# A change to a kernel

A Trainium2 kernel in raw Bass. Each change is traced through the code before it is run; then its result is given, and at the end why.

## The inputs

From the reference program:

~~~python
kernel_name = 'mk_cond_seq_d2_seqx_r2_f8a922'
~~~

The reference program's inputs, by name, type and shape:

~~~text
x: float32 [2, 2048, 512]
cond_256: float32 [2, 128]
L0_cond_norm_w: float32 [512, 128]
L0_cond_up_w: float32 [4096, 512]
L0_cond_down_w: float32 [512, 2048]
L1_cond_Wd: float32 [128, 512]
L1_cond_bd: float32 [128]
L1_cond_Wu: float32 [512, 128]
L1_cond_bu: float32 [512]
L1_cond_Wdd: float32 [65536, 128]
L1_cond_bdd: float32 [65536]
L1_cond_Wdu: float32 [65536, 128]
L1_cond_bdu: float32 [65536]
~~~

## The kernel

This version passes the check below.

~~~python
from contextlib import ExitStack
import numpy as np
import concourse.bass as bass
from concourse import mybir
from concourse.alu_op_type import AluOpType as ALU
F32 = mybir.dt.float32
F16 = mybir.dt.float16
F8 = mybir.dt.float8e4
I32 = mybir.dt.int32
ACT = mybir.ActivationFunctionType
AX_X = mybir.AxisListType.X
AR = bass.bass_isa.ReduceOp
P = 128
B, S, D = 2, 2048, 512
FF = 2048
H = 128
BN = 128
TB = 512
WIDTHS = [TB] * (B * S // TB - 1) + [TB // 2] * 2
NB = len(WIDTHS)
FIRST = [sum(WIDTHS[:i]) for i in range(NB)]
BATCH = [t // S for t in FIRST]
KD = D // P
NP = FF // P
UW = 2 * P
QG = 4
EPS_RMS = 1e-6
EPS_QUANT = 1e-5
DELTA_SCALE = 0.1
ROUND = 1.5 * 2.0 ** 23
EXP_MASK = 0x7F800000
RSQRT_SEED = 0x5F3759DF
NEWTON = 3
U_EXP, X_EXP = 14, 9
NG_HALF = BN * D // (4 * 512)
NG = 2 * NG_HALF
STEPS = NB * NP
EARLY = 2
DW_FIRST, DW_LAST = 4, 82
ASSEMBLE = DW_LAST + 1
def groups_of_step(p):
    if not DW_FIRST <= p <= DW_LAST:
        return range(0)
    def before(q):
        q -= q % NP == NP - 1
        return EARLY + max(q - DW_FIRST, 0) * (NG - EARLY) // (DW_LAST + 1 - DW_FIRST)
    return range(before(p), before(p + 1))
PARKED = (0, 1, 2)
ADAPTER_STEP = {3: ASSEMBLE + 2, 0: 5 * NP + 12, 4: 6 * NP + 2, 5: 7 * NP + 2, 6: 8 * NP + 2}
BACK_STEP = {0: 5 * NP + 9, 2: 7 * NP + 6, 1: 8 * NP + 6}
TAIL = (2, 7), (1, 8)
ADAPTERS = list(ADAPTER_STEP) + list(TAIL[0] + TAIL[1])
TENANTS = [[("x", 0), ("x", 4), ("x", 8)],
           [("x", 1), ("x", 5), ("back", 2)],
           [("x", 2), ("x", 6), ("back", 1)],
           [("x", 3), ("back", 0), ("x", 7)]]
FIRST_IN = [1, 0, 0, 0]
def seat(kind, i):
    return next((slot, t.index((kind, i))) for slot, t in enumerate(TENANTS) if (kind, i) in t)
SQUARES = 8
GROUP_MAX = (3, 7, 14)
STAT_PAIR = 12
def aux_plan():
    def adapter(n):
        return [("mid", n)] + [("up", n, k) for k in range(KD)]
    uses = [("scale", 0), ("stat", 0), ("dw", 0), ("rs", 0), ("dw", 1)]
    for p in range(STEPS):
        i, j = divmod(p, NP)
        uses += [("dw", g) for g in groups_of_step(p)]
        if j == STAT_PAIR and i + 1 < NB:
            uses.append(("stat", i + 1))
        for n, step in ADAPTER_STEP.items():
            if p == step:
                uses += adapter(n)
        if j == NP - 2 and i + 1 < NB:
            uses.append(("rs", i + 1))
        if j == NP - 1 and i > 0:
            uses += [("y", i - 1, k) for k in range(KD)]
    for two in TAIL:
        uses += [("mid", n) for n in two] + [("up", n, k) for n in two for k in range(KD)]
    return {key: n for n, key in enumerate(uses)}
def build(nc, x, cond, norm_w, up_w, down_w, Wd, bd, Wu, bu, Wdd, bdd, Wdu, bdu, out):
    aux = aux_plan()
    aux_keys = list(aux)
    with ExitStack() as ctx:
        def sb(name, shape, dt=F32):
            return ctx.enter_context(nc.sbuf_tensor(name, shape, dt))
        def sem(name):
            return ctx.enter_context(nc.semaphore(name))
        u_hi = sb("u_hi", [P, NP, KD, UW], F16)
        u_lo = sb("u_lo", [P, NP, KD, UW], F16)
        wq = sb("wq", [P, NP, D], F8)
        x_sb = sb("x_sb", [P, 4, KD, TB])
        x_hi = sb("x_hi", [P, KD, TB], F16)
        x_lo = sb("x_lo", [P, KD, TB], F16)
        h_sb = sb("h_sb", [P, NP, TB])
        q_sb = sb("q_sb", [P, NP, TB], F16)
        w_ring = sb("w_ring", [P, 4, 1024])
        gelu = sb("gelu", [P, 2, TB])
        tmp = sb("tmp", [P, 2, TB])
        work = sb("work", [P, TB])
        stage = sb("stage", [P, 2, TB])
        l1_wd = sb("l1_wd", [P, B, KD, BN])
        l1_wu = sb("l1_wu", [P, B, D])
        yscale = sb("yscale", [P, TB])
        hmax = sb("hmax", [P, TB])
        hstep = sb("hstep", [P, TB])
        qscale = sb("qscale", [P, TB])
        ident = sb("ident", [P, P])
        ones = sb("ones", [P, 1])
        cond_sb = sb("cond_sb", [P, 32])
        bd_sb = sb("bd_sb", [P, 1])
        bu_sb = sb("bu_sb", [P, KD])
        cs = sb("cs", [P, KD, B])
        cs_max = sb("cs_max", [P, B])
        cs_all = sb("cs_all", [P, B])
        cs_pow = sb("cs_pow", [P, B])
        cs_mul = sb("cs_mul", [P, B])
        cs_x = sb("cs_x", [P, KD, B])
        um = sb("um", [P, NP])
        um_all = sb("um_all", [P, NP])
        um_pow = sb("um_pow", [P, NP])
        um_mul = sb("um_mul", [P, NP])
        unscale = sb("unscale", [P, B, NP])
        dabs = sb("dabs", [P, 8])
        dsum = sb("dsum", [P, 1])
        dsum_all = sb("dsum_all", [P, 1])
        wmean = sb("wmean", [P, 1])
        wmul = sb("wmul", [P, 1])
        ms = sb("ms", [P, KD])
        ms_half = sb("ms_half", [P, KD])
        rs = sb("rs", [P, 2, KD])
        rs_t = sb("rs_t", [P, KD])
        u_raw = q_sb[:, :, :].rearrange("p c t -> p (c t)").bitcast(F32).rearrange(
            "p (s k m) -> p s k m", s=4, k=KD)
        d_raw = x_sb[:, 3, :, :].rearrange("p (s c) t -> p s (c t)", s=2)
        norm_raw = stage[:, 0, :]
        up_ps = [ctx.enter_context(nc.psum_tensor(f"up_ps{n}", [P, TB], F32)) for n in range(4)]
        aux_ps = [ctx.enter_context(nc.psum_tensor(f"aux_ps{n}", [P, TB], F32)) for n in range(4)]
        def bank(*key):
            return aux_ps[aux[key] % 4]
        s_small = sem("s_small")
        s_u = [sem(f"s_u{n}") for n in range(4)]
        s_d = [sem(f"s_d{n}") for n in range(2)]
        s_w = [sem(f"s_w{n}") for n in range(4)]
        s_x = [sem(f"s_load_x{n}") for n in range(4)]
        s_x0 = [sem(f"s_load_first{k}") for k in range(KD)]
        s_move = [sem(f"s_move{n}") for n in range(2)]
        s_store = [sem(f"s_store{n}") for n in range(4)]
        s_last_store = sem("s_last_store")
        s_zero = sem("s_zero")
        s_const = sem("s_const")
        s_gate = sem("s_gate")
        s_val = sem("s_val")
        s_aux = sem("s_aux")
        s_last = sem("s_last")
        s_um = sem("s_um")
        s_uma = sem("s_uma")
        s_umul = sem("s_umul")
        s_uhi = sem("s_uhi")
        s_ulo = sem("s_ulo")
        s_table = sem("s_table")
        s_cs = sem("s_cs")
        s_cm = sem("s_cm")
        s_cma = sem("s_cma")
        s_ms = sem("s_ms")
        s_sq = sem("s_sq")
        s_sqr = sem("s_sqr")
        s_rs = sem("s_rs")
        s_xs = sem("s_xs")
        s_xhi = sem("s_xhi")
        s_xlo = sem("s_xlo")
        s_gelu = sem("s_gelu")
        s_h = sem("s_h")
        s_gm = sem("s_gm")
        s_m = sem("s_m")
        s_ma = sem("s_ma")
        s_qm = sem("s_qm")
        s_q = sem("s_q")
        s_y = sem("s_y")
        s_x1 = sem("s_x1")
        s_relu = sem("s_relu")
        s_out = sem("s_out")
        s_dabs = sem("s_dabs")
        s_dsum = sem("s_dsum")
        s_dsuma = sem("s_dsuma")
        s_wq = sem("s_wq")
        s_stage = sem("s_stage")
        s_l1w = sem("s_l1w")
        s_chain = sem("s_chain")
        def aux_ready(eng, *key):
            eng.wait_ge(s_aux, aux[key] + 1)
        def reader_done(key):
            kind, i = key[:2]
            def position(n):
                return ADAPTERS.index(n) if n in ADAPTERS else 0
            return {
                "scale": (s_cs, 1),
                "stat": (s_ms, i + 1),
                "rs": (s_xs, KD * (i + 1)),
                "dw": (s_stage, i + 1),
                "y": (s_x1, KD * i + key[-1] + 1),
                "mid": (s_relu, position(i) + 1),
                "up": (s_out, KD * position(i) + key[-1] + 1),
            }[kind]
        block = ctx.enter_context(nc.Block())
        def arrived(kind, i):
            slot, n = seat(kind, i)
            return s_x[slot], 16 * (n + 1 - FIRST_IN[slot])
        def left(kind, i):
            slot, n = seat(kind, i)
            return s_store[slot], 16 * (n + 1)
        def on_chip(kind, i):
            return x_sb[:, seat(kind, i)[0], :, 0:WIDTHS[i]]
        def in_dram(dram, i):
            return dram[:, :, FIRST[i]:FIRST[i] + WIDTHS[i]]
        @block.sync
        def _(sp):
            def load_u(j):
                if j >= 4:
                    sp.wait_ge(s_ulo, j - 3)
                sp.dma_start(u_raw[:, j % 4, :, :], up_w[j]).then_inc(s_u[j % 4], 16)
            def load_d(n):
                if 2 <= n < 10:
                    sp.wait_ge(s_dabs, n - 1)
                elif n >= 10:
                    sp.wait_ge(s_wq, n - 9)
                sp.dma_start(d_raw[:, n % 2, :], down_w[n % 8]).then_inc(s_d[n % 2], 16)
            def load_w(n):
                if n >= 4:
                    sp.wait_ge(s_aux, aux["dw", (n - 4) // 2] + 1)
                src = Wdd if n < NG else Wdu
                sp.dma_start(w_ring[:, n % 4, :], src[n % NG]).then_inc(s_w[n % 4], 16)
            def load(kind, i):
                slot, n = seat(kind, i)
                if n:
                    sp.wait_ge(*left(*TENANTS[slot][n - 1]))
                if (kind, i) == ("x", 3):
                    sp.wait_ge(s_wq, 8)
                if kind == "back":
                    sp.wait_ge(*left("x", i))
                    sp.dma_start(on_chip(kind, i), in_dram(out, i)).then_inc(s_x[slot], 16)
                else:
                    sp.dma_start(on_chip(kind, i), in_dram(x, i)).then_inc(s_x[slot], 16)
            def load_first():
                for k in range(KD):
                    sp.dma_start(on_chip("x", 0)[:, k, :], in_dram(x, 0)[:, k, :])\
                        .then_inc(s_x0[k], 16)
            def park(i):
                sp.wait_ge(s_x1, KD * (i + 1))
                sp.dma_start(in_dram(out, i), on_chip("x", i)).then_inc(left("x", i)[0], 16)
            def store(i):
                tenant = ("back" if i in PARKED else "x", i)
                sp.wait_ge(s_out, KD * (ADAPTERS.index(i) + 1))
                sp.dma_start(in_dram(out, i), on_chip(*tenant)).then_inc(left(*tenant)[0], 16)
            load_first()
            sp.dma_start(norm_raw, norm_w).then_inc(s_small, 16)
            sp.wait_ge(s_zero, 1)
            sp.dma_start(cond_sb[:, 0:B], cond).then_inc(s_small, 16)
            sp.dma_start(bd_sb[:, :], bd).then_inc(s_small, 16)
            sp.dma_start(bu_sb[:, :], bu).then_inc(s_small, 16)
            load_u(0)
            for n in range(2 * EARLY):
                load_w(n)
                if n == 1:
                    load_u(1)
            load_u(2)
            for g in groups_of_step(DW_FIRST):
                load_w(2 * g)
                load_w(2 * g + 1)
            for p in range(STEPS):
                i, j = divmod(p, NP)
                if i == 0 and j + 3 < NP:
                    load_u(j + 3)
                if i == 0 and j % 2 == 0:
                    load_d(j // 2)
                if i == 1 and j < 8:
                    load_d(8 + j)
                if p >= DW_FIRST:
                    for g in groups_of_step(p + 1):
                        load_w(2 * g)
                        load_w(2 * g + 1)
                if p == DW_LAST:
                    for n, parts in ((2 * NG, (Wd, bdd)), (2 * NG + 1, (Wu, bdu))):
                        sp.wait_ge(s_aux, aux["dw", (n - 4) // 2] + 1)
                        for c, part in enumerate(parts):
                            sp.dma_start(w_ring[:, n % 4, 512 * c:512 * c + 512], part)\
                                .then_inc(s_w[n % 4], 16)
                if j == 2 and i - 2 in PARKED:
                    park(i - 2)
                if j == 4 and i + 1 < NB:
                    load("x", i + 1)
                for n in ADAPTERS:
                    if p == ADAPTER_STEP.get(n, STEPS) + 3:
                        store(n)
                    if p == BACK_STEP.get(n):
                        load("back", n)
            for n in ADAPTERS[-4:-1]:
                store(n)
            n = ADAPTERS[-1]
            for k in range(KD):
                sp.wait_ge(s_out, KD * (NB - 1) + k + 1)
                sp.dma_start(in_dram(out, n)[:, k, :], on_chip("x", n)[:, k, :])\
                    .then_inc(s_last_store, 16)
            for slot, tenants in enumerate(TENANTS):
                if tenants[-1][1] == n:
                    sp.wait_ge(s_last_store, 16 * KD)
                else:
                    sp.wait_ge(*left(*tenants[-1]))
        @block.gpsimd
        def _(pool):
            pool.memset(ones[:, :], 1.0).then_inc(s_const, 1)
            pool.memset(ident[:, :], 1.0).then_inc(s_const, 1)
            pool.wait_ge(s_const, 2)
            pool.affine_select(out=ident[:, :], in_=ident[:, :], compare_op=ALU.is_equal, fill=0.0,
                               base=0, pattern=[[-1, P]], channel_multiplier=1).then_inc(s_const, 1)
            def all_u(j):
                pool.wait_ge(s_um, j + 1)
                pool.partition_all_reduce(um_all[:, j:j + 1], um[:, j:j + 1], P, AR.absmax)\
                    .then_inc(s_uma, 1)
            def all_h(i):
                w = WIDTHS[i]
                pool.wait_ge(s_m, i + 1)
                pool.partition_all_reduce(work[:, 0:w], hmax[:, 0:w], P, AR.absmax)\
                    .then_inc(s_ma, 1)
            pool.wait_ge(s_cm, 1)
            pool.partition_all_reduce(cs_all[:, :], cs_max[:, :], P, AR.absmax).then_inc(s_cma, 1)
            for j in range(NP):
                all_u(j)
            all_h(0)
            pool.wait_ge(s_dsum, 1)
            pool.partition_all_reduce(dsum_all[:, :], dsum[:, :], P, AR.add).then_inc(s_dsuma, 1)
            for i in range(1, NB):
                all_h(i)
        @block.scalar
        def _(act):
            def squares(i, ks):
                w = WIDTHS[i]
                for k in ks:
                    if i == 0:
                        act.wait_ge(s_x0[k], 16)
                    elif k == 0:
                        act.wait_ge(*arrived("x", i))
                    n = (KD - 1) * i + k - 1
                    if k == 0:
                        if i:
                            act.wait_ge(s_gm, 2 * (i - 1) + 1)
                        dst = work[:, 0:w]
                    else:
                        if k <= 2 and i:
                            act.wait_ge(s_xlo, KD * i)
                        if k > 2:
                            act.wait_ge(s_sqr, n - 1)
                        dst = tmp[:, k % 2, 0:w]
                    act.activation(dst, x_sb[:, i % 4, k, 0:w], ACT.Square).then_inc(s_sq, 1)
            def x_high(i):
                w = WIDTHS[i]
                if i:
                    act.wait_ge(s_val, NP * i)
                for k in range(KD):
                    act.wait_ge(s_xs, KD * i + k + 1)
                    act.activation(x_hi[:, k, 0:w], tmp[:, k % 2, 0:w], ACT.Copy)\
                        .then_inc(s_xhi, 1)
            def u_high(j):
                act.wait_ge(s_umul, 3 * j + 1)
                act.activation(u_hi[:, j, :, :], u_raw[:, j % 4, :, :], ACT.Copy,
                               scale=um_mul[:, j:j + 1]).then_inc(s_uhi, 1)
            def down_abs(n):
                act.wait_ge(s_d[n % 2], 16 * (n // 2 + 1))
                act.activation(d_raw[:, n % 2, :], d_raw[:, n % 2, :], ACT.Abs,
                               accum_out=dabs[:, n:n + 1]).then_inc(s_dabs, 1)
            def stage_group(g):
                aux_ready(act, "dw", g)
                if g >= 2:
                    act.wait_ge(s_move[g % 2], 16 * B * (g // 2))
                act.activation(stage[:, g % 2, :], bank("dw", g)[:, :], ACT.Copy)\
                    .then_inc(s_stage, 1)
                act.wait_ge(s_stage, g + 1)
                for b in range(B):
                    rows = stage[b:b + 97:32, g % 2, :]
                    if g < NG_HALF:
                        dst = l1_wd[g:g + 97:32, b, :, :].rearrange("q k n -> q (k n)")
                    else:
                        dst = l1_wu[g - NG_HALF:g - NG_HALF + 97:32, b, :]
                    act.dma_start(dst, rows).then_inc(s_move[g % 2], 16)
            def adapter_relu(n):
                a = ADAPTERS.index(n)
                aux_ready(act, "mid", n)
                if a >= 2:
                    aux_ready(act, "up", ADAPTERS[a - 2], KD - 1)
                w = WIDTHS[n]
                act.activation(stage[:, a % 2, 0:w], bank("mid", n)[:, 0:w], ACT.Relu,
                               bias=bd_sb[:, 0:1]).then_inc(s_relu, 1)
            act.wait_ge(s_const, 1)
            act.activation(ms_half[:, 0:1], ones[:, :], ACT.Gelu).then_inc(s_table, 1)
            squares(0, range(KD))
            u_high(0)
            x_high(0)
            u_high(1)
            for g in range(EARLY):
                stage_group(g)
            for p in range(STEPS):
                i, j = divmod(p, NP)
                if i == 0 and j + 2 < NP:
                    u_high(j + 2)
                act.wait_ge(s_gate, p + 1)
                if i == 0:
                    act.wait_ge(s_umul, 3 * (j + 1))
                if p >= 2:
                    act.wait_ge(s_h, p - 1)
                w = WIDTHS[i]
                act.activation(gelu[:, p % 2, 0:w], up_ps[2 * (p % 2)][:, 0:w], ACT.Gelu,
                               scale=unscale[:, BATCH[i], j:j + 1]).then_inc(s_gelu, 1)
                if i == 0 and j % 2 == 1:
                    down_abs(j // 2)
                if j > 0:
                    for g in groups_of_step(p - 1):
                        stage_group(g)
                if 0 <= j - SQUARES < KD - 1 and i + 1 < NB:
                    squares(i + 1, range(2) if j == SQUARES else (j - SQUARES + 1,))
                for n, step in ADAPTER_STEP.items():
                    if p == step + 1:
                        adapter_relu(n)
                if j == NP - 1 and i + 1 < NB:
                    x_high(i + 1)
                if j == NP - 1:
                    for g in groups_of_step(p):
                        stage_group(g)
            for n in ADAPTERS[-4:]:
                adapter_relu(n)
        @block.tensor
        def _(pe):
            def take(*key):
                n = aux[key]
                if n >= 4:
                    pe.wait_ge(*reader_done(aux_keys[n - 4]))
                return aux_ps[n % 4]
            def up_half(p, half, sem_):
                i, j = divmod(p, NP)
                ps = up_ps[2 * (p % 2) + (1 - half)]
                w = WIDTHS[i]
                cols = slice(P * half, P * half + P)
                for k in range(KD):
                    if j == 0 and half == 1:
                        pe.wait_ge(s_xhi, KD * i + k + 1)
                        pe.wait_ge(s_xlo, KD * i + k + 1)
                    whi, wlo = u_hi[:, j, k, cols], u_lo[:, j, k, cols]
                    xhi, xlo = x_hi[:, k, 0:w], x_lo[:, k, 0:w]
                    pe.matmul(ps[:, 0:w], whi, xhi, start=(k == 0), stop=False)
                    pe.matmul(ps[:, 0:w], whi, xlo, start=False, stop=False)
                    mm = pe.matmul(ps[:, 0:w], wlo, xhi, start=False, stop=(k == KD - 1))
                mm.then_inc(sem_, 1)
            def pair(p):
                if p < NP:
                    pe.wait_ge(s_uhi, p + 1)
                    pe.wait_ge(s_ulo, p + 1)
                if p >= 2:
                    pe.wait_ge(s_gelu, p - 1)
                up_half(p, 1, s_gate)
                if p >= 2:
                    pe.wait_ge(s_h, p - 1)
                up_half(p, 0, s_val)
            def adapter_group(g):
                ps = take("dw", g)
                for q in range(4):
                    n = 2 * g + q // 2
                    if q % 2 == 0:
                        pe.wait_ge(s_w[n % 4], 16 * (n // 4 + 1))
                    mm = pe.matmul(ps[32 * q:32 * q + 32, :], cond_sb[:, :],
                                   w_ring[:, n % 4, 512 * (q % 2):512 * (q % 2) + 512],
                                   start=True, stop=True)
                mm.then_inc(s_aux, 1)
            def stat(i):
                ps = take("stat", i)
                pe.wait_ge(s_sqr, (KD - 1) * (i + 1))
                for t in range(WIDTHS[i] // P):
                    mm = pe.matmul(ps[:, t:t + 1], work[:, P * t:P * t + P], ones[:, :],
                                   start=True, stop=True)
                mm.then_inc(s_aux, 1)
            def spread_rs(i):
                ps = take("rs", i)
                pe.wait_ge(s_rs, i + 1)
                for t in range(WIDTHS[i] // P):
                    mm = pe.transpose(ps[:, P * t:P * t + P],
                                      rs[:, i % 2, t:t + 1].to_broadcast([P, P]), ident[:, :])
                mm.then_inc(s_aux, 1)
            def down(i, k):
                ps = take("y", i, k)
                w = WIDTHS[i]
                if k == 0:
                    pe.wait_ge(s_q, NP * (i + 1))
                    pe.wait_ge(s_wq, 8)
                for c in range(NP):
                    mm = pe.matmul(ps[:, 0:w], wq[:, c, P * k:P * k + P], q_sb[:, c, 0:w],
                                   start=(c == 0), stop=(c == NP - 1))
                mm.then_inc(s_aux, 1)
            def last_down(i):
                w = WIDTHS[i]
                banks = up_ps
                for c in range(NP):
                    pe.wait_ge(s_q, NP * i + c + 1)
                    for k in range(KD):
                        mm = pe.matmul(banks[k][:, 0:w], wq[:, c, P * k:P * k + P],
                                       q_sb[:, c, 0:w],
                                       start=(c == 0), stop=(c == NP - 1))
                        if c == NP - 1:
                            mm.then_inc(s_last, 1)
            def adapter_mid(i):
                kind = "back" if i in PARKED else "x"
                ps = take("mid", i)
                w = WIDTHS[i]
                pe.wait_ge(s_l1w, 4)
                if kind == "back":
                    pe.wait_ge(*arrived(kind, i))
                for k in range(KD):
                    if kind == "x":
                        pe.wait_ge(s_x1, KD * i + k + 1)
                    mm = pe.matmul(ps[:, 0:w], l1_wd[:, BATCH[i], k, :], on_chip(kind, i)[:, k, :],
                                   start=(k == 0), stop=(k == KD - 1))
                mm.then_inc(s_aux, 1)
            def adapter_up(i):
                a = ADAPTERS.index(i)
                w = WIDTHS[i]
                pe.wait_ge(s_relu, a + 1)
                for k in range(KD):
                    ps = take("up", i, k)
                    pe.matmul(ps[:, 0:w], l1_wu[:, BATCH[i], P * k:P * k + P], stage[:, a % 2, 0:w],
                              start=True, stop=True).then_inc(s_aux, 1)
            pe.wait_ge(s_const, 3)
            pe.wait_ge(s_small, 64)
            ps = take("scale", 0)
            for k in range(KD):
                mm = pe.matmul(ps[:, B * k:B * k + B], norm_raw[:, P * k:P * k + P],
                               cond_sb[:, 0:B], start=True, stop=True)
            mm.then_inc(s_aux, 1)
            stat(0)
            adapter_group(0)
            spread_rs(0)
            adapter_group(1)
            for p in range(STEPS):
                i, j = divmod(p, NP)
                pair(p)
                for g in groups_of_step(p):
                    adapter_group(g)
                if j == STAT_PAIR and i + 1 < NB:
                    stat(i + 1)
                for n, step in ADAPTER_STEP.items():
                    if p == step:
                        adapter_mid(n)
                    if p == step + 1:
                        adapter_up(n)
                if j == NP - 2 and i + 1 < NB:
                    spread_rs(i + 1)
                if j == NP - 1:
                    if i > 0:
                        for k in range(KD):
                            down(i - 1, k)
            for two in TAIL:
                if two == TAIL[-1]:
                    last_down(NB - 1)
                for n in two:
                    adapter_mid(n)
                for n in two:
                    adapter_up(n)
        @block.vector
        def _(dve):
            links = [0]
            def link(ins):
                ins.then_inc(s_chain, 1)
                links[0] += 1
                dve.wait_ge(s_chain, links[0])
            def power_of_two(pow_, mul, top, exp, last):
                link(dve.tensor_scalar(mul, top, 1e-30, None, ALU.max))
                link(dve.tensor_scalar(pow_.bitcast(I32), mul.bitcast(I32), EXP_MASK, None,
                                       ALU.bitwise_and))
                ins = dve.tensor_scalar(mul.bitcast(I32), pow_.bitcast(I32), -1.0,
                                        float((254 + exp) * 2 ** 23), ALU.mult, ALU.add)
                last(ins)
            def u_max(j):
                dve.wait_ge(s_u[j % 4], 16 * (j // 4 + 1))
                dve.tensor_reduce(um[:, j:j + 1],
                                  u_raw[:, j % 4, :, :].rearrange("p k m -> p (k m)"), AX_X,
                                  ALU.max, apply_absolute_value=True).then_inc(s_um, 1)
            def u_scale(j):
                dve.wait_ge(s_uma, j + 1)
                power_of_two(um_pow[:, j:j + 1], um_mul[:, j:j + 1], um_all[:, j:j + 1], U_EXP,
                             lambda ins: ins.then_inc(s_umul, 1))
                for b in range(B):
                    dve.tensor_scalar(unscale[:, b, j:j + 1], um_pow[:, j:j + 1],
                                      2.0 ** -(U_EXP + X_EXP), cs_pow[:, b:b + 1],
                                      ALU.mult, ALU.mult).then_inc(s_umul, 1)
            def u_low(j):
                dve.wait_ge(s_uhi, j + 1)
                dve.wait_ge(s_umul, 3 * j + 1)
                flat = lambda t: t.rearrange("p k m -> p (k m)")
                dve.scalar_tensor_tensor(out=flat(u_lo[:, j, :, :]),
                                         in0=flat(u_raw[:, j % 4, :, :]),
                                         scalar=um_mul[:, j:j + 1], in1=flat(u_hi[:, j, :, :]),
                                         op0=ALU.mult, op1=ALU.subtract).then_inc(s_ulo, 1)
            def condition():
                aux_ready(dve, "scale", 0)
                ins = dve.tensor_scalar(cs[:, :, :].rearrange("p k b -> p (k b)"),
                                        bank("scale", 0)[:, 0:KD * B], 1.0, None, ALU.add)
                ins.then_inc(s_cs, 1)
                dve.wait_ge(s_cs, 1)
                dve.tensor_reduce(cs_max[:, :], cs[:, :, :].rearrange("p k b -> p b k"), AX_X,
                                  ALU.max, apply_absolute_value=True).then_inc(s_cm, 1)
            def condition_scale():
                dve.wait_ge(s_cma, 1)
                power_of_two(cs_pow[:, :], cs_mul[:, :], cs_all[:, :], X_EXP, link)
                for b in range(B):
                    link(dve.tensor_scalar(cs_x[:, :, b], cs[:, :, b], cs_mul[:, b:b + 1], None,
                                           ALU.mult))
            def add_squares(i, ks):
                for k in ks:
                    dve.wait_ge(s_sq, KD * i + k + 1)
                    n = (KD - 1) * i + k
                    if k > 1:
                        dve.wait_ge(s_sqr, n - 1)
                    w = WIDTHS[i]
                    dve.tensor_tensor(work[:, 0:w], work[:, 0:w], tmp[:, k % 2, 0:w], ALU.add)\
                        .then_inc(s_sqr, 1)
            def rsqrt(i):
                aux_ready(dve, "stat", i)
                w = WIDTHS[i] // P
                ins = dve.tensor_scalar(ms[:, 0:w], bank("stat", i)[:, 0:w], 1.0 / D, EPS_RMS,
                                        ALU.mult, ALU.add)
                ins.then_inc(s_ms, 1)
                dve.wait_ge(s_ms, i + 1)
                if i == 0:
                    dve.wait_ge(s_table, 1)
                a, half, t, y = ms[:, 0:w], ms_half[:, 0:w], rs_t[:, 0:w], rs[:, i % 2, 0:w]
                link(dve.tensor_scalar(half, a, -0.5, None, ALU.mult))
                link(dve.tensor_scalar(t.bitcast(I32), a.bitcast(I32), 1, None,
                                       ALU.logical_shift_right))
                link(dve.tensor_scalar(y.bitcast(I32), t.bitcast(I32), -1.0, float(RSQRT_SEED),
                                       ALU.mult, ALU.add))
                for n in range(NEWTON):
                    link(dve.tensor_tensor(t, y, y, ALU.mult))
                    link(dve.tensor_tensor(t, t, half, ALU.mult))
                    ins = dve.scalar_tensor_tensor(out=y, in0=t, scalar=1.5, in1=y,
                                                   op0=ALU.add, op1=ALU.mult)
                    if n < NEWTON - 1:
                        link(ins)
                ins.then_inc(s_rs, 1)
            def xs(i, k):
                w = WIDTHS[i]
                if k == 0:
                    aux_ready(dve, "rs", i)
                    dve.wait_ge(s_sqr, (KD - 1) * (i + 1))
                if k >= 2:
                    dve.wait_ge(s_xlo, KD * i + k - 1)
                dve.scalar_tensor_tensor(
                    out=tmp[:, k % 2, 0:w], in0=bank("rs", i)[:, 0:w],
                    scalar=cs_x[:, k, BATCH[i]:BATCH[i] + 1], in1=x_sb[:, i % 4, k, 0:w],
                    op0=ALU.mult, op1=ALU.mult).then_inc(s_xs, 1)
            def x_low(i, k):
                w = WIDTHS[i]
                dve.wait_ge(s_xhi, KD * i + k + 1)
                dve.wait_ge(s_xs, KD * i + k + 1)
                dve.tensor_tensor(x_lo[:, k, 0:w], tmp[:, k % 2, 0:w], x_hi[:, k, 0:w],
                                  ALU.subtract).then_inc(s_xlo, 1)
            def prepare(i):
                for k in range(KD):
                    x_low(i, k)
                    if k + 2 < KD:
                        xs(i, k + 2)
            def multiply(p):
                i, j = divmod(p, NP)
                dve.wait_ge(s_val, p + 1)
                dve.wait_ge(s_gelu, p + 1)
                if i == 0:
                    dve.wait_ge(s_umul, 3 * (j + 1))
                else:
                    dve.wait_ge(s_q, p + 1 - NP)
                w = WIDTHS[i]
                dve.scalar_tensor_tensor(out=h_sb[:, j, 0:w], in0=up_ps[2 * (p % 2) + 1][:, 0:w],
                                         scalar=unscale[:, BATCH[i], j:j + 1],
                                         in1=gelu[:, p % 2, 0:w], op0=ALU.mult, op1=ALU.mult)\
                    .then_inc(s_h, 1)
            def group_max(i, g):
                c = QG * g
                dve.wait_ge(s_h, NP * i + c + QG)
                w = WIDTHS[i]
                src = h_sb[:, c:c + QG, 0:w].rearrange("p c t -> p t c")
                if g == 0:
                    if i:
                        dve.wait_ge(s_ma, i)
                    link(dve.tensor_reduce(hmax[:, 0:w], src, AX_X, ALU.max,
                                           apply_absolute_value=True))
                    return
                if g == 2 and i + 1 < NB:
                    aux_ready(dve, "stat", i + 1)
                link(dve.tensor_reduce(work[:, 0:w], src, AX_X, ALU.max, apply_absolute_value=True))
                ins = dve.tensor_tensor(hmax[:, 0:w], hmax[:, 0:w], work[:, 0:w], ALU.max)
                if g == NP // QG - 1:
                    ins.then_inc(s_m, 1)
                else:
                    ins.then_inc(s_gm, 1)
                    dve.wait_ge(s_gm, 2 * i + g)
            def scales(i):
                w = WIDTHS[i]
                dve.wait_ge(s_ma, i + 1)
                link(dve.tensor_scalar(hstep[:, 0:w], work[:, 0:w], EPS_QUANT, 1.0 / 127.0,
                                       ALU.max, ALU.mult))
                link(dve.reciprocal(qscale[:, 0:w], hstep[:, 0:w]))
            def y_scale(i):
                w = WIDTHS[i]
                link(dve.tensor_scalar(yscale[:, 0:w], hstep[:, 0:w], wmean[:, 0:1], None, ALU.mult))
            def q_product(i, c):
                w = WIDTHS[i]
                h = h_sb[:, c, 0:w]
                dve.tensor_tensor(h, h, qscale[:, 0:w], ALU.mult).then_inc(s_qm, 1)
            def q_round(i, c):
                w = WIDTHS[i]
                if c == 0 and i:
                    aux_ready(dve, "y", i - 1, KD - 1)
                dve.wait_ge(s_qm, NP * i + c + 1)
                dve.tensor_scalar(q_sb[:, c, 0:w], h_sb[:, c, 0:w], ROUND, -ROUND, ALU.add,
                                  ALU.add).then_inc(s_q, 1)
            def residual_product(i, k):
                w = WIDTHS[i]
                if i == NB - 1:
                    dve.wait_ge(s_last, k + 1)
                    y = up_ps[k][:, 0:w]
                else:
                    aux_ready(dve, "y", i, k)
                    y = bank("y", i, k)[:, 0:w]
                dve.tensor_tensor(y, y, yscale[:, 0:w], ALU.mult).then_inc(s_y, 1)
                return y
            def residual(i, ks):
                y = residual_product(i, ks[0])
                for k in ks:
                    ahead = residual_product(i, k + 1) if k + 1 in ks else None
                    xk = on_chip("x", i)[:, k, :]
                    dve.wait_ge(s_y, KD * i + k + 1)
                    dve.tensor_tensor(xk, y, xk, ALU.add).then_inc(s_x1, 1)
                    y = ahead
            def finish(i, k):
                aux_ready(dve, "up", i, k)
                w = WIDTHS[i]
                xk = on_chip("back" if i in PARKED else "x", i)[:, k, :]
                dve.scalar_tensor_tensor(out=xk, in0=bank("up", i, k)[:, 0:w],
                                         scalar=bu_sb[:, k:k + 1], in1=xk,
                                         op0=ALU.add, op1=ALU.add).then_inc(s_out, 1)
            def down_mean():
                dve.wait_ge(s_dabs, 8)
                dve.tensor_reduce(dsum[:, :], dabs[:, :], AX_X, ALU.add).then_inc(s_dsum, 1)
            def down_scale():
                dve.wait_ge(s_dsuma, 1)
                link(dve.tensor_scalar(wmean[:, :], dsum_all[:, :], 1.0 / (D * FF), 1e-5,
                                       ALU.mult, ALU.max))
                link(dve.reciprocal(wmul[:, :], wmean[:, :]))
            def down_quantise(n):
                dve.wait_ge(s_d[n % 2], 16 * (4 + n // 2 + 1))
                raw = d_raw[:, n % 2, :]
                link(dve.tensor_scalar(raw, raw, wmul[:, 0:1], 1.0, ALU.mult, ALU.min))
                link(dve.tensor_scalar(raw, raw, -1.0, ROUND, ALU.max, ALU.add))
                dve.tensor_scalar(wq[:, 2 * n:2 * n + 2, :].rearrange("p c d -> p (c d)"), raw,
                                  ROUND, None, ALU.subtract, saturate=False).then_inc(s_wq, 1)
            def assemble():
                for n in range(2):
                    dve.wait_ge(s_move[n], 16 * B * NG // 2)
                for n, dst in ((0, l1_wd[:, :, :, :].rearrange("p b k n -> p b (k n)")),
                               (1, l1_wu[:, :, :])):
                    slot = (2 * NG + n) % 4
                    dve.wait_ge(s_w[slot], 16 * (NG // 2) + 32)
                    for b in range(B):
                        link(dve.tensor_tensor(dst[:, b, :], dst[:, b, :],
                                               w_ring[:, slot, 512:1024], ALU.add))
                        dve.scalar_tensor_tensor(out=dst[:, b, :], in0=dst[:, b, :],
                                                 scalar=DELTA_SCALE, in1=w_ring[:, slot, 0:512],
                                                 op0=ALU.mult, op1=ALU.add).then_inc(s_l1w, 1)
            dve.memset(cond_sb[:, :], 0.0).then_inc(s_zero, 1)
            add_squares(0, range(1, KD))
            condition()
            u_max(0)
            condition_scale()
            u_scale(0)
            rsqrt(0)
            u_low(0)
            xs(0, 0)
            xs(0, 1)
            prepare(0)
            u_max(1)
            u_scale(1)
            for p in range(STEPS):
                i, j = divmod(p, NP)
                if i == 0:
                    if j + 2 < NP:
                        u_max(j + 2)
                    if j + 1 < NP:
                        u_low(j + 1)
                    if j + 2 < NP:
                        u_scale(j + 2)
                if i:
                    if j == 0:
                        q_product(i - 1, 0)
                    if j + 1 < NP:
                        q_product(i - 1, j + 1)
                    q_round(i - 1, j)
                if j == NP - 1 and i + 1 < NB:
                    xs(i + 1, 0)
                    xs(i + 1, 1)
                multiply(p)
                if 1 <= j - SQUARES < KD and i + 1 < NB:
                    add_squares(i + 1, (j - SQUARES,))
                if j == STAT_PAIR + 1 and i + 1 < NB:
                    rsqrt(i + 1)
                if j in GROUP_MAX:
                    group_max(i, GROUP_MAX.index(j))
                if i == 1 and j < 8:
                    down_quantise(j)
                if p == ASSEMBLE:
                    assemble()
                for n, step in ADAPTER_STEP.items():
                    if p == step + 2:
                        for k in range(KD):
                            finish(n, k)
                if j == NP - 1:
                    if i + 1 < NB:
                        prepare(i + 1)
                    group_max(i, NP // QG - 1)
                    if i == 0:
                        down_mean()
                        scales(i)
                        down_scale()
                    else:
                        y_scale(i - 1)
                        residual(i - 1, range(0, 1))
                        scales(i)
                        residual(i - 1, range(1, KD))
            i = NB - 1
            q_product(i, 0)
            for c in range(NP):
                if c + 1 < NP:
                    q_product(i, c + 1)
                q_round(i, c)
                for a in range(2):
                    if c - 8 - 4 * a in (0, 1):
                        for k in (0, 1):
                            finish(TAIL[0][a], 2 * (c - 8 - 4 * a) + k)
            y_scale(i)
            residual(i, range(KD))
            for n in TAIL[1]:
                for k in range(KD):
                    finish(n, k)
def kernel(x, cond_256, L0_cond_norm_w, L0_cond_up_w, L0_cond_down_w, L1_cond_Wd, L1_cond_bd,
           L1_cond_Wu, L1_cond_bu, L1_cond_Wdd, L1_cond_bdd, L1_cond_Wdu, L1_cond_bdu):
    import concourse.bacc as bacc
    from concourse.bass_utils import run_bass_kernel_spmd
    lay = {
        "x": np.asarray(x).reshape(B * S, KD, P).transpose(2, 1, 0),
        "cond": np.asarray(cond_256).T,
        "norm_w": np.asarray(L0_cond_norm_w).T,
        "up_w": np.asarray(L0_cond_up_w).reshape(2, NP, P, KD, P).transpose(1, 4, 3, 0, 2)
            .reshape(NP, P, KD, UW),
        "down_w": np.asarray(L0_cond_down_w).reshape(D, NP // 2, 2, P).transpose(1, 3, 2, 0)
            .reshape(NP // 2, P, 2 * D),
        "Wd": np.asarray(L1_cond_Wd).reshape(BN, KD, P).transpose(2, 1, 0).reshape(P, KD * BN),
        "bd": np.asarray(L1_cond_bd).reshape(BN, 1),
        "Wu": np.asarray(L1_cond_Wu).T,
        "bu": np.asarray(L1_cond_bu).reshape(KD, P).T,
        "Wdd": np.asarray(L1_cond_Wdd).reshape(BN, KD, 4, NG_HALF, H).transpose(3, 4, 2, 1, 0)
            .reshape(NG_HALF, H, 2, 1024).transpose(0, 2, 1, 3).reshape(NG, H, 1024),
        "bdd": np.asarray(L1_cond_bdd).reshape(BN, KD, P).transpose(2, 1, 0).reshape(P, KD * BN),
        "Wdu": np.asarray(L1_cond_Wdu).reshape(D, 4, NG_HALF, H).transpose(2, 3, 1, 0)
            .reshape(NG_HALF, H, 2, 1024).transpose(0, 2, 1, 3).reshape(NG, H, 1024),
        "bdu": np.asarray(L1_cond_bdu).reshape(D, BN).T,
    }
    nc = bacc.Bacc("TRN2", target_bir_lowering=False, num_devices=1)
    arrays, args = {}, []
    for name, a in lay.items():
        a = np.ascontiguousarray(a)
        arrays[f"in_{name}"] = a
        args.append(nc.dram_tensor(f"in_{name}", a.shape, mybir.dt.from_np(a.dtype),
                                   kind="ExternalInput").ap())
    args.append(nc.dram_tensor("out", (P, KD, B * S), F32, kind="ExternalOutput").ap())
    build(nc, *args)
    got = run_bass_kernel_spmd(nc, [arrays], core_ids=[0]).results[0]["out"]
    return np.ascontiguousarray(got.transpose(2, 1, 0)).reshape(B, S, D)
~~~

## The check

Each version is built for the chip and then run in the instruction-level simulator with its race detector on. The run must end, and the outputs must be finite and agree with the reference within bounds. A version can fail by a data race, a semaphore race, a deadlock, NaN or inf, wrong values, a read of memory that it has not written, or a refusal by the build. The simulator fills memory that was never written with NaN and refuses most reads of bytes that still belong to an earlier tile.

## Change 1, to the kernel above

~~~diff
--- before.py
+++ after.py
@@ -36,7 +36,7 @@
 NG = 2 * NG_HALF
 STEPS = NB * NP
 EARLY = 2
-DW_FIRST, DW_LAST = 4, 82
+DW_FIRST, DW_LAST = 4, 80
 ASSEMBLE = DW_LAST + 1
 def groups_of_step(p):
     if not DW_FIRST <= p <= DW_LAST:
@@ -46,8 +46,8 @@
         return EARLY + max(q - DW_FIRST, 0) * (NG - EARLY) // (DW_LAST + 1 - DW_FIRST)
     return range(before(p), before(p + 1))
 PARKED = (0, 1, 2)
-ADAPTER_STEP = {3: ASSEMBLE + 2, 0: 5 * NP + 12, 4: 6 * NP + 2, 5: 7 * NP + 2, 6: 8 * NP + 2}
-BACK_STEP = {0: 5 * NP + 9, 2: 7 * NP + 6, 1: 8 * NP + 6}
+ADAPTER_STEP = {3: ASSEMBLE + 2, 0: 5 * NP + 10, 4: 6 * NP + 2, 5: 7 * NP + 2, 6: 8 * NP + 2}
+BACK_STEP = {0: 5 * NP + 7, 2: 7 * NP + 6, 1: 8 * NP + 6}
 TAIL = (2, 7), (1, 8)
 ADAPTERS = list(ADAPTER_STEP) + list(TAIL[0] + TAIL[1])
 TENANTS = [[("x", 0), ("x", 4), ("x", 8)],
@@ -295,18 +295,16 @@
                         store(n)
                     if p == BACK_STEP.get(n):
                         load("back", n)
-            for n in ADAPTERS[-4:-1]:
+            for n in TAIL[0]:
                 store(n)
-            n = ADAPTERS[-1]
-            for k in range(KD):
-                sp.wait_ge(s_out, KD * (NB - 1) + k + 1)
-                sp.dma_start(in_dram(out, n)[:, k, :], on_chip("x", n)[:, k, :])\
-                    .then_inc(s_last_store, 16)
-            for slot, tenants in enumerate(TENANTS):
-                if tenants[-1][1] == n:
-                    sp.wait_ge(s_last_store, 16 * KD)
-                else:
-                    sp.wait_ge(*left(*tenants[-1]))
+            for a, tenant in ((NB - 2, ("back", TAIL[1][0])), (NB - 1, ("x", TAIL[1][1]))):
+                for k in range(KD):
+                    sp.wait_ge(s_out, KD * a + k + 1)
+                    sp.dma_start(in_dram(out, tenant[1])[:, k, :], on_chip(*tenant)[:, k, :])\
+                        .then_inc(s_last_store, 16)
+            sp.wait_ge(s_last_store, 16 * 2 * KD)
+            for n in ADAPTERS[:-2]:
+                sp.wait_ge(*left("back" if n in PARKED else "x", n))
         @block.gpsimd
         def _(pool):
             pool.memset(ones[:, :], 1.0).then_inc(s_const, 1)
@@ -401,8 +399,6 @@
                 stage_group(g)
             for p in range(STEPS):
                 i, j = divmod(p, NP)
-                if i == 0 and j + 2 < NP:
-                    u_high(j + 2)
                 act.wait_ge(s_gate, p + 1)
                 if i == 0:
                     act.wait_ge(s_umul, 3 * (j + 1))
@@ -411,6 +407,8 @@
                 w = WIDTHS[i]
                 act.activation(gelu[:, p % 2, 0:w], up_ps[2 * (p % 2)][:, 0:w], ACT.Gelu,
                                scale=unscale[:, BATCH[i], j:j + 1]).then_inc(s_gelu, 1)
+                if i == 0 and j + 2 < NP:
+                    u_high(j + 2)
                 if i == 0 and j % 2 == 1:
                     down_abs(j // 2)
                 if j > 0:
@@ -435,31 +433,40 @@
                 if n >= 4:
                     pe.wait_ge(*reader_done(aux_keys[n - 4]))
                 return aux_ps[n % 4]
-            def up_half(p, half, sem_):
+            def up_chunk(p, half, k):
                 i, j = divmod(p, NP)
-                ps = up_ps[2 * (p % 2) + (1 - half)]
-                w = WIDTHS[i]
+                w = WIDTHS[i]
+                ps = up_ps[2 * (p % 2) + (1 - half)][:, 0:w]
                 cols = slice(P * half, P * half + P)
-                for k in range(KD):
-                    if j == 0 and half == 1:
-                        pe.wait_ge(s_xhi, KD * i + k + 1)
-                        pe.wait_ge(s_xlo, KD * i + k + 1)
-                    whi, wlo = u_hi[:, j, k, cols], u_lo[:, j, k, cols]
-                    xhi, xlo = x_hi[:, k, 0:w], x_lo[:, k, 0:w]
-                    pe.matmul(ps[:, 0:w], whi, xhi, start=(k == 0), stop=False)
-                    pe.matmul(ps[:, 0:w], whi, xlo, start=False, stop=False)
-                    mm = pe.matmul(ps[:, 0:w], wlo, xhi, start=False, stop=(k == KD - 1))
-                mm.then_inc(sem_, 1)
+                whi, wlo = u_hi[:, j, k, cols], u_lo[:, j, k, cols]
+                xhi, xlo = x_hi[:, k, 0:w], x_lo[:, k, 0:w]
+                pe.matmul(ps, whi, xhi, start=(k == 0), stop=False)
+                pe.matmul(ps, whi, xlo, start=False, stop=False)
+                mm = pe.matmul(ps, wlo, xhi, start=False, stop=(k == KD - 1))
+                if k == KD - 1:
+                    mm.then_inc(s_gate if half else s_val, 1)
             def pair(p):
-                if p < NP:
+                i, j = divmod(p, NP)
+                if i == 0:
                     pe.wait_ge(s_uhi, p + 1)
                     pe.wait_ge(s_ulo, p + 1)
                 if p >= 2:
                     pe.wait_ge(s_gelu, p - 1)
-                up_half(p, 1, s_gate)
+                if j == 0:
+                    if p >= 2:
+                        pe.wait_ge(s_h, p - 1)
+                    for k in range(KD):
+                        pe.wait_ge(s_xhi, KD * i + k + 1)
+                        pe.wait_ge(s_xlo, KD * i + k + 1)
+                        up_chunk(p, 1, k)
+                        up_chunk(p, 0, k)
+                    return
+                for k in range(KD):
+                    up_chunk(p, 1, k)
                 if p >= 2:
                     pe.wait_ge(s_h, p - 1)
-                up_half(p, 0, s_val)
+                for k in range(KD):
+                    up_chunk(p, 0, k)
             def adapter_group(g):
                 ps = take("dw", g)
                 for q in range(4):
@@ -660,9 +667,11 @@
                 dve.wait_ge(s_xs, KD * i + k + 1)
                 dve.tensor_tensor(x_lo[:, k, 0:w], tmp[:, k % 2, 0:w], x_hi[:, k, 0:w],
                                   ALU.subtract).then_inc(s_xlo, 1)
-            def prepare(i):
+            def prepare(i, aside={}):
                 for k in range(KD):
                     x_low(i, k)
+                    if k in aside:
+                        aside[k]()
                     if k + 2 < KD:
                         xs(i, k + 2)
             def multiply(p):
@@ -781,17 +790,13 @@
             u_low(0)
             xs(0, 0)
             xs(0, 1)
-            prepare(0)
-            u_max(1)
-            u_scale(1)
+            prepare(0, {0: lambda: u_max(1), 2: lambda: u_scale(1)})
             for p in range(STEPS):
                 i, j = divmod(p, NP)
-                if i == 0:
+                if i == 0 and j + 1 < NP:
+                    u_low(j + 1)
                     if j + 2 < NP:
                         u_max(j + 2)
-                    if j + 1 < NP:
-                        u_low(j + 1)
-                    if j + 2 < NP:
                         u_scale(j + 2)
                 if i:
                     if j == 0:
@@ -803,6 +808,10 @@
                     xs(i + 1, 0)
                     xs(i + 1, 1)
                 multiply(p)
+                for n, step in ADAPTER_STEP.items():
+                    if p == step + 2:
+                        for k in range(KD):
+                            finish(n, k)
                 if 1 <= j - SQUARES < KD and i + 1 < NB:
                     add_squares(i + 1, (j - SQUARES,))
                 if j == STAT_PAIR + 1 and i + 1 < NB:
@@ -813,10 +822,6 @@
                     down_quantise(j)
                 if p == ASSEMBLE:
                     assemble()
-                for n, step in ADAPTER_STEP.items():
-                    if p == step + 2:
-                        for k in range(KD):
-                            finish(n, k)
                 if j == NP - 1:
                     if i + 1 < NB:
                         prepare(i + 1)
~~~

### Trace

1. Diff in order.
   - `DW_LAST` goes 82 to 80, so `ASSEMBLE` is 81, `ADAPTER_STEP[3]` is 83, and `groups_of_step` and `aux_plan` shift.
   - `ADAPTER_STEP[0]` is 90 and `BACK_STEP[0]` is 87.
   - SP tail: stores of 1 and 8 go per k on `s_last_store`; the final waits change.
   - ScalarE: `u_high(j + 2)` moves after the gelu.
   - TensorE: `up_half` becomes `up_chunk`; at j = 0 both halves interleave over `up_ps`.
   - VectorE: `prepare` gains `aside`; `u_low` goes before `u_max`; `finish` moves to just after `multiply`.

2. Group schedule. NG = 64, EARLY = 2, NP = 16. `before(81)` = 2 + 77*62//77 = 64, so every group is issued. First trip: `before(4)` = `before(5)` = 2, so step 4 is empty. Late trips: step 77 has group 60, step 78 none, step 79 (j = 15) has 61 and 62, step 80 has 63. Weights for step 80 load at SP trip 79; the final `Wd`/`Wu` loads at trip 80 wait for group 62, the last reader of ring slots 0 and 1. `assemble` expects 16*32 + 32 = 544 on slots 0 and 1: 32 loads plus two parts. The counts agree.

3. Can the late groups stall on the aux ring? The order is dw59, stat5, dw60, rs5, dw61, dw62, y(3,0..3), dw63, mid3, up3×4. y(3,1) waits for rs5's reader, `s_xs` 24, reached inside `prepare(5)`, which needs only `x_high(5)`. y(3,2) and y(3,3) wait for stages 61 and 62, which ScalarE runs at j = 15 after `x_high`. dw63 waits for `s_x1` 13 from `residual(3)`. No producer depends on a later TensorE instruction, so no cycle forms here.

4. Assemble at step 81. It waits `s_move` 1024 on both. Group 63 is staged by ScalarE at p = 81 after gelu 81, which does not depend on the rest of VectorE's trip 81. `adapter_mid(3)` at 83 waits `s_l1w` 4; `s_x1` for block 3 came at p = 79. Its relu writes `stage[:, 0]` only after that chain, hence after all stage DMAs completed.

5. Adapter 0 at 90. Does the TensorE order still match `aux_plan`? The plan gives mid 0 and up 0 at 90, then stat 6 at 92, rs 6 at 94. TensorE issues mid at 90, up at 91, `stat(6)` at 92. They agree. `stat(6)` is four after up(0,0), so `reader_done` asks for `s_out` from `finish(0, 0)`. VectorE does it at p = 92 after `multiply(92)`, which needs only `pair(92)`, issued before `stat(6)`. `rsqrt(6)` comes at trip 93, after `finish`. The wait is reachable.

6. Back load of block 0 at 87 into slot 3. `store(3)` is issued at SP trip 86, after `finish(3)` at 85. `load` waits `s_store[3]` 16, so the store has landed, and `left("x", 0)`, `s_store[0]` 16, from the park at trip 34. TensorE waits `s_x[3]` 32 at `adapter_mid(0)`. `store(0)` at 93 raises `s_store[3]` to 32, which `load("x", 7)` at trip 100 waits for. Neither a tenant nor its threshold is crossed.

7. SP tail. `ADAPTERS` is 3, 0, 4, 5, 6, 2, 7, 1, 8. `TAIL[0]` stores 2 and 7. The loop then pairs a = 7 with back 1 and a = 8 with x 8, waiting `s_out` 29..32 and 33..36, the order of VectorE's last finishes. Eight DMAs give 128 = 16*2*KD, the only threshold awaited on `s_last_store`, so a partial count cannot pass. `ADAPTERS[:-2]` then waits 16 and 32 and 48 on slot 3, 32 on slot 0, 32 and 48 on slot 1, 32 on slot 2. Store 1 no longer raises `s_store[2]`; nobody waits 48 there. Every store is covered before the end.

8. ScalarE move. Does `u_high(2)` after gelu 0 close a loop? Gelu 0 needs `s_gate` 1, from `pair(0)`, which needs `u_high(0)` and `u_low(0)`, both before the loops. `u_high(2)` needs `s_umul` 7 from VectorE trip 0, which first runs `u_low(1)`, needing `u_high(1)` from before ScalarE's loop. Middle, j = 7: `u_high(9)` needs `u_scale(9)` at VectorE trip 7, behind `u_low(8)`, behind `u_high(8)` at ScalarE trip 6. Last: `u_high(15)` at trip 13; `u_low(15)` at VectorE trip 14. `pair(p)` needs `u_high(p)` from ScalarE trip p - 2, which needs only gate p - 1. The chain always steps backward.

9. `u_raw` reuse. `load_u(j)` waits `s_ulo` j - 3, and `u_low` waits `s_uhi`, so both late readers of the slot are done; `u_max` precedes them through the scale. Moving `u_low` ahead of `u_max` releases the slot earlier but after the same reads. The guard `j + 1 < NP` still covers j = 14.

10. `prepare(0, ...)`. Order: x_low 0, u_max 1, xs 2, x_low 1, xs 3, x_low 2, u_scale 1, x_low 3. `u_max(1)` waits the load of slot 1, issued early by SP. `u_scale(1)` waits GpSimd's reduction 1, which needs only `s_um` 2. ScalarE sits in `x_high(0)`, waiting only on `s_xs`; xs 2 and 3 are not behind ScalarE's `u_high(1)`. `cs_pow` was linked earlier. `links` stays in program order.

11. Interleaved halves. Do two open groups disturb each other? Gate goes to `up_ps[2*(p % 2)]`, value to the next one; each is [128, 512] fp32, 2 KiB, its own bank. The Trainium skill's PSUM page says `first_mm` clears bits only in the bank holding the output, so the k = 0 start on the value bank leaves the gate sums. For p = 16, `s_gelu` 15 and `s_h` 15 come before either write, covering the readers of step 14. `multiply(14)` does not need `pair(16)`. `x_hi`/`x_lo` waits come per k before both chunks.

12. The increments: half 1 posts `s_gate`, half 0 `s_val`, each on its own k = 3 last matmul. The skill's TensorE page has matmuls completing in program order, so earlier chunks are complete too. For j > 0, `s_h` still guards the value half. At j = 15 value still comes last, so `x_high`'s `s_val` guard covers all reads of `x_hi`, and `multiply(15)` orders `x_low`.

13. `finish` moved. It runs at 85 (j = 5), 92 (j = 12), 100, 116, 132 (j = 4). `add_squares` is at j = 9..11, `rsqrt` at 13, group maxima at 3, 7, 14 and 15: no shared trip, hence no changed dependency.

14. Weighing: the riskiest new access is the value half's early write at j = 0, closed by `pe.wait_ge(s_h, p - 1)` before the loop; the aux order around adapter 0 and the tail counts also hold. No fault was found, so the version should pass.

Verdict before the run: it passes the check (chance of passing: 92 in 100).

### Result

The version passed the check.

## Why change 1 passed

A near version deadlocked:

~~~text
DeadlockException: Deadlock detected!
simulate(): machine quiescent with 9 timeline(s) still parked — deadlock:
  Core 0: PE waits for DVE, DVE waits for PE.
  Core 0: PE is stuck at I-4896 (EventSemaphore, just before kernel.py:484): s_out (Sem158) is 4 and must be >= 5. DVE I-8223 (TensorScalarPtr, kernel.py:752) would add 1, but comes 2 instructions after I-8220, where DVE is stuck; 31 more instructions would add to it.
  Core 0: DVE is stuck at I-8220 (EventSemaphore, just before kernel.py:686): s_val (Sem129) is 93 and must be >= 94. PE I-4935 (Matmult, kernel.py:445) would add 1, but comes 33 instructions after I-4896, where PE is stuck; 50 more instructions would add to it.
[cut]
~~~

From that version to this one:

~~~diff
--- before.py
+++ after.py
@@ -37,5 +37,5 @@
 STEPS = NB * NP
 EARLY = 2
-DW_FIRST, DW_LAST = 4, 81
+DW_FIRST, DW_LAST = 4, 80
 ASSEMBLE = DW_LAST + 1
 def groups_of_step(p):
@@ -47,6 +47,6 @@
     return range(before(p), before(p + 1))
 PARKED = (0, 1, 2)
-ADAPTER_STEP = {3: ASSEMBLE + 2, 0: 5 * NP + 11, 4: 6 * NP + 2, 5: 7 * NP + 2, 6: 8 * NP + 2}
-BACK_STEP = {0: 5 * NP + 8, 2: 7 * NP + 6, 1: 8 * NP + 6}
+ADAPTER_STEP = {3: ASSEMBLE + 2, 0: 5 * NP + 10, 4: 6 * NP + 2, 5: 7 * NP + 2, 6: 8 * NP + 2}
+BACK_STEP = {0: 5 * NP + 7, 2: 7 * NP + 6, 1: 8 * NP + 6}
 TAIL = (2, 7), (1, 8)
 ADAPTERS = list(ADAPTER_STEP) + list(TAIL[0] + TAIL[1])
~~~

The rule is in the code: `take` makes a TensorE step wait for the reader of the aux key four places back, so issue order must follow `aux_plan`, and that reader must be reachable without a later TensorE instruction.

The place at risk is adapter 0 beside `stat(6)` at step 92 (`STAT_PAIR` is 12). At `5 * NP + 10` = 90, mid goes at 90, up at 91, and `stat(6)` at 92 after `pair(92)`. Its key is four after ("up", 0, 0), so it needs `s_out` 5. VectorE gives that at p = 92, after `multiply(92)`, with nothing later from TensorE required.

The near version has `5 * NP + 11` = 91. The plan still puts the four up keys before ("stat", 6), but TensorE runs `if j == STAT_PAIR` before the adapter loop. So at 92 `stat(6)` comes first and waits for `s_out` 5, while `adapter_up(0)` stands behind it and `finish(0, 0)` is due only at p = 93. The message agrees: `s_out` is 4 and must reach 5, and VectorE is parked on `s_val` 94, `multiply(93)`'s wait for `pair(93)`, 33 TensorE instructions on.

At 92, as in the first kernel, the plan lists stat before mid.

On a chip. No chip run of this version is shown, and a pass in the simulator leaves that open.

The trace in hindsight. Step 5 decided it: the plan order, the four-place distance and `s_out` at p = 92 are right, and this is the place where the near version hung.

Two statements are too narrow, without effect. Step 5's "which needs only `pair(92)`": `multiply(92)` waits for `s_val` 93, `s_gelu` 93 and `s_q` 77. Step 8's "which needs only gate p - 1": `u_high(p)` also waits for `s_umul` 3p + 1, and the gelu before it for `s_umul` and, from trip 2, `s_h`.

The result settles, for the simulator, the doubts about the tail stores (128 on `s_last_store`), the late groups and the interleaved halves. No step rested on left-out lines.

To carry over. When a step number moves in a kernel that shares PSUM banks by a planned order, list the TensorE issue order within each step beside the plan, and check that the reader four keys back is reachable without a later TensorE instruction.
